# A change to a kernel

A Trainium2 kernel in raw Bass. Each change is traced through the code before it is run; then its result is given, and at the end why.

## The inputs

From the reference program:

~~~python
kernel_name = 'mk_early_fusion_d1_tok_img768_r4_7822e2'
~~~

The reference program's inputs, by name, type and shape:

~~~text
x: float32 [32, 3, 224, 224]
txt: float32 [32, 128, 192]
L0_tok_W_lin: float32 [192, 768]
L0_tok_b_lin: float32 [192]
L0_tok_cls_token: float32 [1, 192]
L0_attn_qkv_w: float32 [3, 192, 192]
L0_attn_c_proj_w: float32 [192, 192]
L0_ffn_shared_gate: float32 [192, 384]
L0_ffn_shared_up: float32 [192, 384]
L0_ffn_shared_down: float32 [384, 192]
L0_ffn_routed_gate: float32 [3, 192, 384]
L0_ffn_routed_up: float32 [3, 192, 384]
L0_ffn_routed_down: float32 [3, 384, 192]
L0_ffn_router_w: float32 [192, 3]
L0_ffn_routing_bias: float32 [3]
~~~

## The kernel

This version passes the check below. Parts that the changes do not touch are left out, as marked.

~~~python
from contextlib import ExitStack
import concourse.bass as bass
from concourse import mybir
F32 = mybir.dt.float32
F32R = mybir.dt.float32r
I32 = mybir.dt.int32
ALU = mybir.AluOpType
ACT = mybir.ActivationFunctionType
AX_X = mybir.AxisListType.X
BATCH, CHANNELS, IMAGE = 32, 3, 224
GRID = 14
PATCH = IMAGE // GRID
PATCH_DIM = CHANNELS * PATCH * PATCH
PATCHES = GRID * GRID
TXT, DIM = 128, 192
HEADS, HEAD_DIM = 12, 16
EXPERTS, INNER = 3, 384
FFNS = EXPERTS + 1
TOKENS = 1 + PATCHES + TXT
LN_EPS, RMS_EPS, ATTN_SCALE = 1e-5, 1.1920928955078125e-07, 0.12
RSQRT_MAGIC = 0x5F3759DF
RSQRT_STEPS = 11
P = 128
KT = PATCH_DIM // P
TILES = 3
# ... lines 26 to 28 left out
COLS = COLS0 + 2 * P
TILE_AT = [0, COLS0, COLS0 + P]
TILE_COLS = [COLS0, P, P]
QK = 2 * DIM
REST = DIM - P
WIDE = DIM + REST
PAIRS = HEADS // 2
GROUP = 4
GROUPS = HEADS // GROUP
SLOT = 32
P_COLS = COLS + 3 * P
W_QKV, W_PROJ, W_FFN = 0, 3 * DIM, 4 * DIM
W_ROUTER = W_FFN + FFNS * 2 * INNER
R_COLS = EXPERTS + EXPERTS % 2
W_ALL = W_ROUTER + R_COLS
CHUNKS = INNER // P
UNITS = FFNS * CHUNKS
PE_ORDER = """
# ... lines 47 to 49 left out
score_a5 value1 gate5 score_b5 norm1_turn0 up5 gate6 norm1_turn1 up6 down2 gate7 value2 up7
y_to_rows0 y_to_rows1 y_to_rows2 gate8 up8 project_qk0 y_to_cols0 y_to_cols1 down3 project_qk1
project_qk2 down4 project_y gate9 up9 gate10 down5 up10 project_v gate11 up11 norm2_turn0
norm2_turn1 down6 router down7
""".split()
ACT_ORDER = """
q_keep0 residual q_keep1 tanh0 q_keep2 tanh1 q_keep3 q_keep4 q_keep5 exp_a0 exp_b0 tanh2 exp_a1
exp_b1 tanh3 exp_b2 exp_a2 exp_b3 exp_a3 norm1_apply tanh4 exp_a4 y_keep0 exp_b4 exp_a5 tanh5
y_keep1 tanh6 exp_b5 tanh7 norm1_hi0 norm1_hi1 y_keep2 tanh8 y_hi0 y_hi1 square tanh9 tanh10
norm2_apply tanh11 v_keep0 v_keep1 norm2_hi0 norm2_hi1 qk_hi0 qk_hi1 lo_copy0 lo_copy1 router_exp
""".split()
DVE_ORDER = """
k_keep0 gate0 k_keep1 k_keep2 up0 k_keep3 k_keep4 gate1 up1 k_keep5 gate2 h0 norm1_stats0 up2
norm1_stats1 norm1_stats2 norm1_newton0 norm1_newton1 norm1_newton2 norm1_newton3 norm1_newton4
norm1_newton5 norm1_newton6 norm1_newton7 norm1_newton8 gate3 sum0 norm1_newton9 norm1_newton10
norm1_newton11 up3 gate4 sum1 up4 gate5 up5 gate6 up6 sum2 norm1_lo0 norm1_lo1 gate7 up7 y_rows
gate8 up8 y_lo0 y_lo1 sum3 rms_sum0 sum4 rms_sum1 h1 rms_newton0 norm2_stats0 rms_newton1
norm2_stats1 rms_newton2 norm2_stats2 gate9 norm2_newton0 norm2_newton1 norm2_newton2 rms_newton3
norm2_newton3 norm2_newton4 rms_newton4 norm2_newton5 norm2_newton6 norm2_newton7 rms_newton5
norm2_newton8 up9 norm2_newton9 rms_newton6 norm2_newton10 sum5 norm2_newton11 gate10 rms_newton7
rotate0 rms_newton8 up10 rotate1 rms_newton9 gate11 rms_newton10 up11 rotate2 norm2_lo0 norm2_lo1
sum6 lo_part0 lo_part1 router_bias_add sum7 router_pick0 router_pick1 router_pick2 router_pick3
router_pick4 router_pick5 router_pick6 router_pick7
""".split()
def named(step):
    name = step.rstrip("0123456789")
    return (name, int(step[len(name):] or 0)) if name != "h" else (step, 0)
class Signal:
    def __init__(self, sem, per_batch):
        self.sem, self.per_batch = sem, per_batch
    def at(self, batch, count):
        return self.per_batch * batch + count
def later(batch):
    return not (isinstance(batch, int) and batch == 0)
def build(nc, xp, txt, w_tok, bias, cls, w_a, w_b, w_down, b_router, rot_cos, rot_sin,
          mask0, mask1, identity, out):
    with ExitStack() as ctx:
        def sb(name, shape, dt=F32):
            return ctx.enter_context(nc.sbuf_tensor(name, shape, dt))
        def signal(name, per_batch):
            return Signal(ctx.enter_context(nc.semaphore(name)), per_batch)
        ident = sb("ident", [P, P])
        ident_r = sb("ident_r", [P, P], F32R)
        bias_rows = sb("bias_rows", [P, DIM])
        router_bias = sb("router_bias", [P, EXPERTS])
        cos_t = sb("cos_t", [P, TILES, HEAD_DIM])
        sin_t = sb("sin_t", [P, TILES, HEAD_DIM // 2])
        causal0 = sb("causal0", [REAL0, COLS0])
        causal1 = sb("causal1", [P, P])
# ... lines 99 to 104 left out
        h0 = sb("h0", [P, TILES, DIM])
# ... lines 106 to 117 left out
        residual = sb("residual", [P, TILES, DIM])
# ... lines 119 to 123 left out
        y_rows = sb("y_rows", [P, TILES, WIDE])
# ... lines 125 to 129 left out
        x_n2 = sb("x_n2", [P, TILES, WIDE])
        xt2 = sb("xt2", [P, 4, COLS], F32R)
        logit = sb("logit", [P, TILES, EXPERTS])
        route = sb("route", [P, 8, TILES, EXPERTS])
# ... lines 134 to 137 left out
        ps = ctx.enter_context(nc.psum_tensor("ps", [P, 8, 512], F32))
        GATE, UP, DOWN = 5, 6, 7
        s_const = ctx.enter_context(nc.semaphore("constants_loaded"))
        RAW = 4
        s_raw = [ctx.enter_context(nc.semaphore(f"raw_weights_{j}_loaded")) for j in range(RAW)]
        s_down = ctx.enter_context(nc.semaphore("raw_down_loaded"))
        s_split = ctx.enter_context(nc.semaphore("weights_split"))
        s_clear = ctx.enter_context(nc.semaphore("buffers_cleared"))
        s_halve = ctx.enter_context(nc.semaphore("down_halved"))
# ... lines 147 to 161 left out
        gate_done = signal("gate_done", UNITS)
        up_done = signal("up_done", UNITS)
        down_done = signal("down_done", 2 * FFNS)
        router_done = signal("router_done", 1)
        res_kept = signal("res_kept", 1)
        n1_applied = signal("n1_applied", 1)
        xt_hi = signal("xt_hi", 2)
# ... lines 169 to 177 left out
        n2_applied = signal("n2_applied", 1)
        xt2_hi = signal("xt2_hi", 2)
        tanh_done = signal("tanh_done", UNITS)
        exp_logit = signal("exp_logit", 1)
# ... lines 182 to 193 left out
        h1_ready = signal("h1_ready", 1)
        n2_ready = signal("n2_ready", 1)
        xt2_lo = signal("xt2_lo", 2)
        logit_ready = signal("logit_ready", 1)
        gate_used = signal("gate_used", UNITS)
        h_ready = signal("h_ready", UNITS)
        summed = signal("summed", 2 * FFNS)
        chain1 = signal("chain1", 3 + RSQRT_STEPS + 2 + RSQRT_STEPS)
        chain2 = signal("chain2", 1 + 3 + RSQRT_STEPS + 8)
        def shaped(view, dims, offset=0):
            return bass.AP(view.tensor, view.offset + offset, [list(view.ap[0]), *dims])
        def f32(view):
            return view.bitcast(F32)
        def hi_lo(a, part):
            first, step = ((0, 2), (0, 3))[a] if part == 0 else ((1, 2), (1, 1))[a]
            return shaped(qk_split[a][:], [[4 * HEAD_DIM, TILES * HEADS], [step * HEAD_DIM, 2], [1, HEAD_DIM]],
                          first * HEAD_DIM)
# ... lines 211 to 215 left out
        def turns(engine, turn):
            turn(-1, True, False, False)
            turn(0, True, True, False)
            turn(1, True, True, True)
            with engine.Fori(2, BATCH - 1) as i:
                turn(i, True, True, True)
            turn(BATCH - 1, False, True, True)
            turn(BATCH, False, False, True)
        @block.sync
        def _(sp):
            sp.dma_start(w_tok_s[:], w_tok).then_inc(s_const, 16)
            sp.dma_start(x_s[:], xp[0]).then_inc(x_loaded.sem, 16)
            sp.dma_start(bias_rows[:], bias.partition_broadcast(P)).then_inc(s_const, 16)
            sp.wait_ge(s_clear, 1)
            sp.dma_start(h0[REAL0 - 1:REAL0, 0, :], cls).then_inc(s_const, 16)
            sp.dma_start(h0[:, 2, :], txt[0]).then_inc(txt_loaded.sem, 16)
            sp.dma_start(ident[:], identity).then_inc(s_const, 16)
            sp.dma_start(cos_t[:], rot_cos).then_inc(s_const, 16)
            sp.dma_start(sin_t[:], rot_sin).then_inc(s_const, 16)
            sp.dma_start(causal0[:], mask0).then_inc(s_const, 16)
            sp.dma_start(causal1[:], mask1).then_inc(s_const, 16)
            sp.dma_start(router_bias[:], b_router.partition_broadcast(P)).then_inc(s_const, 16)
            for j in range(RAW):
                if j >= 2:
                    sp.wait_ge(s_split, 4 * (j - 1))
                sp.dma_start(raw_a[j], w_a[:, j * piece:(j + 1) * piece]).then_inc(s_raw[j], 16)
                sp.dma_start(raw_b[j], w_b[:, j * piece:(j + 1) * piece]).then_inc(s_raw[j], 16)
            sp.dma_start(w_down_s[:], w_down).then_inc(s_down, 16)
            def turn(i, s1, s2, s3):
                b1, b2, b3 = i + 1, i, i - 1
                if s1 and s2:
                    sp.wait_ge(res_kept.sem, res_kept.at(b2, 1))
                    sp.wait_ge(n1_applied.sem, n1_applied.at(b2, 1))
                    sp.dma_start(h0[:, 2, :], txt[b1]).then_inc(txt_loaded.sem, 16)
                if s1 and not (isinstance(i, int) and b1 + 1 >= BATCH):
                    sp.wait_ge(embedded.sem, embedded.at(b1, 2))
                    sp.dma_start(x_s[:], xp[b1 + 1]).then_inc(x_loaded.sem, 16)
                if s3:
                    sp.wait_ge(summed.sem, summed.at(b3, 2 * FFNS))
                    sp.dma_start(out[b3, 1:REAL0, :], o[0:PATCHES0, 0, :]).then_inc(stored.sem, 16)
                    sp.dma_start(out[b3, 0:1, :], o[PATCHES0:REAL0, 0, :]).then_inc(stored.sem, 16)
                    sp.dma_start(out[b3, REAL0:REAL0 + P, :], o[:, 1, :]).then_inc(stored.sem, 16)
                    sp.dma_start(out[b3, REAL0 + P:TOKENS, :], o[:, 2, :]).then_inc(stored.sem, 16)
            turn(-1, True, False, False)
            turn(0, True, True, False)
            turn(1, True, True, True)
            with sp.Fori(2, BATCH - 2) as i:
                turn(i, True, True, True)
            turn(BATCH - 2, True, True, True)
            turn(BATCH - 1, False, True, True)
            turn(BATCH, False, False, True)
            sp.wait_ge(stored.sem, stored.at(BATCH - 1, 64))
        @block.tensor
        def _(pe):
            def mm(dst, lhs, rhs, first, last):
                return nc.tensor.matmul(dst, lhs, rhs, start=first, stop=last)
            def turned(dst, src):
                return nc.tensor.transpose(dst, src, ident[0:src.shape[0], 0:src.shape[0]])
            def tile_cols(t):
                return slice(TILE_AT[t], TILE_AT[t] + TILE_COLS[t])
            def row_cols(t):
                return slice(TILE_AT[t], TILE_AT[t] + P)
            def split_by_rows(dst, act_t, cols, w0, w1):
                w = slice(w0, w1)
                mm(dst, act_t[:, 0, cols], wa_hi[:, w], True, False)
                mm(dst, act_t[:, 0, cols], wa_lo[:, w], False, False)
                mm(dst, act_t[:, 1, cols], wa_hi[:, w], False, False)
                mm(dst, act_t[:, 2, cols], wb[:, w], False, False)
                return mm(dst, act_t[:, 3, cols], wb[:, w], False, True)
            def split_by_cols(dst, act_t, w0):
                w = slice(w0, w0 + P)
                mm(dst, wa_hi[:, w], act_t[:, 0, :], True, False)
                mm(dst, wa_hi[:, w], act_t[:, 1, :], False, False)
                mm(dst, wa_lo[:, w], act_t[:, 0, :], False, False)
                mm(dst, wb[:, w], act_t[:, 2, :], False, False)
                return mm(dst, wb[:, w], act_t[:, 3, :], False, True)
            def turn_rows(half, rows, bank, done):
                for t in range(TILES):
                    last = turned(ps[:, bank + half, tile_cols(t)], rows[0:TILE_COLS[t], t, half * P:half * P + P])
                last.then_inc(done.sem, 1)
            def qk_turn(n, b):
                m, bank = n // 2, n % 4
                if n == 0:
                    pe.wait_ge(qk_hi.sem, qk_hi.at(b, 2))
                    pe.wait_ge(lo_copied.sem, lo_copied.at(b, 2))
                    if later(b):
                        pe.wait_ge(xt2_hi.sem, xt2_hi.at(b - 1, 2))
                        pe.wait_ge(xt2_lo.sem, xt2_lo.at(b - 1, 2))
                if n >= 4:
                    kept = kt_kept if n % 2 else qt_kept
# ... lines 306 to 312 left out
            def embed(t, b, s2):
                if t == 0:
                    pe.wait_ge(x_loaded.sem, x_loaded.at(b, 16))
                    if s2 and later(b - 1):
                        pe.wait_ge(logit_ready.sem, logit_ready.at(b - 2, 1))
                n = [PATCHES0, P][t]
                at = [0, PATCHES0][t]
                for j in range(KT):
                    last = mm(ps[0:n, 4, t * DIM:(t + 1) * DIM], x_s[:, j, at:at + n], w_tok_s[:, j, :], j == 0, j == KT - 1)
                last.then_inc(embedded.sem, 1)
# ... lines 323 to 343 left out
            def value(g, b, s1):
                if g == 0:
                    pe.wait_ge(v_kept.sem, v_kept.at(b, 2))
                    if s1:
                        pe.wait_ge(h0_ready.sem, h0_ready.at(b + 1, 2))
                    else:
                        pe.wait_ge(logit_ready.sem, logit_ready.at(b - 1, 1))
                else:
                    pe.wait_ge(y_kept.sem, y_kept.at(b, g))
                pe.wait_ge(masked_a.sem, masked_a.at(b, 2 * g + 2))
# ... lines 354 to 373 left out
            def project_qk(t, b, s2):
                if t == 0:
                    pe.wait_ge(xt_hi.sem, xt_hi.at(b, 2))
                    pe.wait_ge(xt_lo.sem, xt_lo.at(b, 2))
                    if s2:
                        pe.wait_ge(y_ready.sem, y_ready.at(b - 1, 1))
                split_by_rows(ps[:, t, 0:QK], xt, row_cols(t), W_QKV, W_QKV + QK).then_inc(qk_done.sem, 1)
            def project_v(b, s2):
                if s2:
                    if later(b):
                        pe.wait_ge(h1_ready.sem, h1_ready.at(b - 1, 1))
                for t in range(TILES):
                    last = split_by_rows(ps[:, 3 + t // 2, (t % 2) * DIM:(t % 2 + 1) * DIM], xt, row_cols(t),
                                         W_QKV + QK, W_QKV + 3 * DIM)
                    if t:
                        last.then_inc(v_done.sem, 1)
            def project_y(b):
                pe.wait_ge(yt_hi.sem, yt_hi.at(b, 2))
                pe.wait_ge(yt_lo.sem, yt_lo.at(b, 2))
                for t in range(TILES):
                    last = split_by_rows(ps[:, 3 + t // 2, (t % 2) * DIM:(t % 2 + 1) * DIM], yt, row_cols(t),
                                         W_PROJ, W_PROJ + DIM)
                    if t:
                        last.then_inc(proj_done.sem, 1)
            def router(b):
                pe.wait_ge(xt2_hi.sem, xt2_hi.at(b, 2))
                pe.wait_ge(xt2_lo.sem, xt2_lo.at(b, 2))
                for t in range(TILES):
                    last = split_by_rows(ps[:, 4, t * R_COLS:(t + 1) * R_COLS], xt2, row_cols(t), W_ROUTER, W_ALL)
                last.then_inc(router_done.sem, 1)
            def gate(k, b):
                if k == 0:
                    pe.wait_ge(xt2_hi.sem, xt2_hi.at(b, 2))
                    pe.wait_ge(xt2_lo.sem, xt2_lo.at(b, 2))
                if k or later(b):
                    pe.wait_ge(gate_used.sem, gate_used.at(b, k))
                w = W_FFN + (k // CHUNKS) * 2 * INNER + (k % CHUNKS) * P
                split_by_cols(ps[:, GATE, 0:COLS], xt2, w).then_inc(gate_done.sem, 1)
            def up(k, b):
                if k == 0:
                    pe.wait_ge(xt2_hi.sem, xt2_hi.at(b, 2))
                    pe.wait_ge(xt2_lo.sem, xt2_lo.at(b, 2))
                if k or later(b):
                    pe.wait_ge(h_ready.sem, h_ready.at(b, k))
                w = W_FFN + (k // CHUNKS) * 2 * INNER + (k % CHUNKS) * P + INNER
                split_by_cols(ps[:, UP, 0:COLS], xt2, w).then_inc(up_done.sem, 1)
            def down(n, b):
                e = n // 2
                if n % 2 == 0:
                    pe.wait_ge(h_ready.sem, h_ready.at(b, CHUNKS * (e + 1)))
                if n or later(b):
                    pe.wait_ge(summed.sem, summed.at(b, n))
                for t in ([0, 1] if n % 2 == 0 else [2]):
                    for c in range(CHUNKS):
                        last = mm(ps[:, DOWN, (t % 2) * DIM:(t % 2 + 1) * DIM], ht[:, e % 2, c, row_cols(t)],
                                  w_down_s[:, CHUNKS * e + c, :], c == 0, c == CHUNKS - 1)
                last.then_inc(down_done.sem, 1)
            def turn(i, s1, s2, s3):
                b1, b2, b3 = i + 1, i, i - 1
                for name in PE_ORDER:
                    step, k = named(name)
                    if step == "qk_turn" and s2:
                        qk_turn(k, b2)
                    if step == "embed" and s1:
                        embed(k, b1, s2)
                    if step == "score_a" and s2:
                        score_a(k, b2)
                    if step == "score_b" and s2:
                        score_b(k, b2)
                    if step == "value" and s2:
                        value(k, b2, s1)
                    if step == "norm1_turn" and s1:
                        pe.wait_ge(n1_applied.sem, n1_applied.at(b1, 1))
                        if s2:
                            pe.wait_ge(exp0_done.sem, exp0_done.at(b2, PAIRS))
                        turn_rows(k, x_n, 0, n1_turned)
                    if step == "y_to_rows" and s2:
                        y_to_rows(k, b2, s1)
                    if step == "y_to_cols" and s2:
                        pe.wait_ge(y_ready.sem, y_ready.at(b2, 1))
                        turn_rows(k, y_rows, 3, yt_turned)
                    if step == "project_y" and s2:
                        project_y(b2)
                    if step == "project_qk" and s1:
                        project_qk(k, b1, s2)
                    if step == "project_v" and s1:
                        project_v(b1, s2)
                    if step == "router" and s2:
                        router(b2)
                    if step == "norm2_turn" and s2:
                        pe.wait_ge(n2_applied.sem, n2_applied.at(b2, 1))
                        if s1:
                            pe.wait_ge(v_kept.sem, v_kept.at(b1, 2))
                        turn_rows(k, x_n2, 3, n2_turned)
                    if step == "gate" and s3:
                        gate(k, b3)
                    if step == "up" and s3:
                        up(k, b3)
                    if step == "down" and s3:
                        down(k, b3)
            pe.wait_ge(s_const, 16 * 9)
            pe.wait_ge(s_split, 4 * RAW)
            pe.wait_ge(s_halve, 2)
            turns(pe, turn)
        @block.scalar
        def _(act):
            def copy(dst, src):
                return nc.scalar.activation(dst, src, ACT.Copy)
            def apply_norm(dst, src, coef):
                for t in range(TILES):
                    for a, z in ((0, 0), (P, REST)):
                        last = nc.scalar.activation(dst[:, t, a + z:DIM + z], src[:, t, a:DIM], ACT.Identity,
                                                    bias=coef[:, 3, t:t + 1], scale=coef[:, 0, t:t + 1])
                return last
            def turn(i, s1, s2, s3):
                b1, b2, b3 = i + 1, i, i - 1
                for name in ACT_ORDER:
                    step, k = named(name)
                    if step == "residual" and s2:
                        act.wait_ge(h0_ready.sem, h0_ready.at(b2, 2))
                        act.wait_ge(txt_loaded.sem, txt_loaded.at(b2, 16))
                        if later(b2):
                            act.wait_ge(h1_ready.sem, h1_ready.at(b2 - 1, 1))
                        copy(residual[:], h0[:]).then_inc(res_kept.sem, 1)
                    if step == "norm1_apply" and s1:
                        act.wait_ge(n1_ready.sem, n1_ready.at(b1, 1))
                        if later(b1):
                            act.wait_ge(n1_turned.sem, n1_turned.at(b1 - 1, 2))
                        apply_norm(x_n, h0, rstd).then_inc(n1_applied.sem, 1)
                    if step == "norm1_hi" and s1:
                        if later(b1):
# ... lines 505 to 560 left out
                    if step == "norm2_apply" and s2:
                        act.wait_ge(n2_ready.sem, n2_ready.at(b2, 1))
                        if later(b2):
                            act.wait_ge(n2_turned.sem, n2_turned.at(b2 - 1, 2))
                        apply_norm(x_n2, h1, rstd2).then_inc(n2_applied.sem, 1)
                    if step == "norm2_hi" and s2:
                        if s3:
                            act.wait_ge(up_done.sem, up_done.at(b3, UNITS))
                        act.wait_ge(n2_turned.sem, n2_turned.at(b2, k + 1))
                        copy(xt2[:, 2 * k, :], ps[:, 3 + k, 0:COLS]).then_inc(xt2_hi.sem, 1)
                    if step == "router_exp" and s2:
                        act.wait_ge(logit_ready.sem, logit_ready.at(b2, 1))
                        nc.scalar.activation(route[:, 0], logit[:], ACT.Exp, scale=-1.0).then_inc(exp_logit.sem, 1)
                    if step == "tanh" and s3:
                        act.wait_ge(gate_done.sem, gate_done.at(b3, k + 1))
                        if k or later(b3):
                            act.wait_ge(gate_used.sem, gate_used.at(b3, k))
                        nc.scalar.activation(tanh_g[:], ps[:, GATE, 0:COLS], ACT.Tanh, scale=0.5).then_inc(tanh_done.sem, 1)
            turns(act, turn)
        @block.gpsimd
        def _(pool):
            def mask_a(p, b):
                slot = (2 * p) % (2 * GROUP)
                pool.wait_ge(exp0_done.sem, exp0_done.at(b, p + 1))
                d0 = probs[0:REAL0, slot:slot + 2, 0:COLS0]
                nc.gpsimd.tensor_tensor(d0, d0, shaped(causal0[:], [[0, 2], [1, COLS0]]), ALU.mult).then_inc(masked_a.sem, 1)
            def mask_b(p, b):
                slot = (2 * p) % (2 * GROUP)
                pool.wait_ge(exp1_done.sem, exp1_done.at(b, p + 1))
                d1 = probs[:, slot:slot + 2, COLS:P_COLS]
                d1 = shaped(d1, [[P_COLS, 2], [2 * P, 2], [1, P]])
                nc.gpsimd.tensor_tensor(d1, d1, shaped(causal1[:], [[0, 2], [0, 2], [1, P]]), ALU.mult).then_inc(masked_b.sem, 1)
            def turn(i, s1, s2, s3):
                if s2:
                    for p in range(PAIRS):
                        mask_a(p, i)
                        mask_b(p, i)
            turns(pool, turn)
        @block.vector
        def _(dve):
            v = nc.vector
            steps = {chain1: 0, chain2: 0}
            def link(chain, instruction):
                steps[chain] += 1
                instruction.then_inc(chain.sem, 1)
            def chained(chain, b):
                if steps[chain] or later(b):
                    dve.wait_ge(chain.sem, chain.at(b, steps[chain]))
            def rsqrt_step(n, chain, b, x, y, tmp):
                chained(chain, b)
# ... lines 611 to 629 left out
            def norm_newton(n, chain, b, mv, coef, ready):
                if n < RSQRT_STEPS:
                    rsqrt_step(n, chain, b, coef[:, 1, :], coef[:, 0, :], coef[:, 2, :])
                else:
                    chained(chain, b)
                    v.scalar_tensor_tensor(out=coef[:, 3, :], in0=mv[:, :, 0], scalar=-1.0, in1=coef[:, 0, :],
                                           op0=ALU.mult, op1=ALU.mult).then_inc(ready.sem, 1)
            def keep_low(h, dst, src_bank, hi_signal, b, lo_signal):
                dve.wait_ge(hi_signal.sem, hi_signal.at(b, h + 1))
                v.tensor_tensor(dst[:, 2 * h + 1, :], ps[:, src_bank + h, 0:COLS], f32(dst[:, 2 * h, :]),
                                ALU.subtract).then_inc(lo_signal.sem, 1)
# ... lines 641 to 649 left out
            def rotate(part, b):
# ... lines 651 to 663 left out
                if part == 1:
                    r = shaped(rotated[:], [[HEAD_DIM, TILES * 2 * HEADS], [half, 2], [1, quarter]])
                    cr = crossed[:].rearrange("p t h (a d) -> p (t h) a d", a=2)
                    dve.wait_ge(banks_read.sem, banks_read.at(b, 1))
                    v.tensor_tensor(r, r, cr, ALU.add).then_inc(rot_added.sem, 1)
                if part == 2:
                    dve.wait_ge(rot_added.sem, rot_added.at(b, 1))
# ... lines 671 to 679 left out
            def lo_part(a, b):
                dve.wait_ge(qk_hi.sem, qk_hi.at(b, a + 1))
                hi, lo = f32(hi_lo(a, 0)), hi_lo(a, 1)
                v.tensor_tensor(lo[:, :, 0], normed[a][:], hi[:, :, 0], ALU.subtract).then_inc(qk_lo.sem, 1)
            def router_bias_add(b):
                bias3 = shaped(router_bias[:], [[0, TILES], [1, EXPERTS]])
                raw_logits = shaped(ps[:, 4, 0:1], [[R_COLS, TILES], [1, EXPERTS]])
                dve.wait_ge(router_done.sem, router_done.at(b, 1))
                v.tensor_tensor(logit[:], raw_logits, bias3, ALU.add).then_inc(logit_ready.sem, 1)
            def router_pick(n, b):
                s = [route[:, 2, :, e] for e in range(EXPERTS)]
                keep = [route[:, 3, :, e] for e in range(EXPERTS)]
                m = [route[:, 4, :, e] for e in range(EXPERTS)]
                if n == 0:
                    dve.wait_ge(exp_logit.sem, exp_logit.at(b, 1))
                    link(chain2, v.tensor_scalar(route[:, 1], route[:, 0], 1.0, None, ALU.add))
                    return
                chained(chain2, b)
                if n == 1:
                    link(chain2, v.reciprocal(route[:, 2], route[:, 1]))
                elif n == 2:
                    v.tensor_tensor(m[0], s[1], s[2], ALU.min)
                    v.tensor_tensor(m[1], s[1], s[0], ALU.is_gt)
                    v.tensor_tensor(m[2], s[0], s[1], ALU.min)
                    link(chain2, v.tensor_tensor(keep[1], s[1], s[2], ALU.is_ge))
                elif n == 3:
                    v.tensor_tensor(keep[0], s[0], m[0], ALU.is_ge)
                    v.tensor_tensor(keep[1], keep[1], m[1], ALU.max)
                    link(chain2, v.tensor_tensor(keep[2], s[2], m[2], ALU.is_gt))
                elif n == 4:
                    link(chain2, v.tensor_tensor(route[:, 5], route[:, 2], route[:, 3], ALU.mult))
                elif n == 5:
                    link(chain2, v.tensor_reduce(route[:, 4, :, 0], route[:, 5], AX_X, ALU.add))
                elif n == 6:
                    link(chain2, v.reciprocal(route[:, 4, :, 1], route[:, 4, :, 0]))
                else:
                    total = shaped(route[:, 4, :, 1:2], [[EXPERTS, TILES], [0, EXPERTS]])
                    link(chain2, v.tensor_tensor(route[:, 6], route[:, 5], total, ALU.mult))
            def gate(k, b):
                if k or later(b):
                    dve.wait_ge(h_ready.sem, h_ready.at(b, k))
                dve.wait_ge(tanh_done.sem, tanh_done.at(b, k + 1))
                v.scalar_tensor_tensor(out=gated[:], in0=tanh_g[:], scalar=1.0, in1=ps[:, GATE, 0:COLS],
                                       op0=ALU.add, op1=ALU.mult).then_inc(gate_used.sem, 1)
            def up(k, b):
                dve.wait_ge(up_done.sem, up_done.at(b, k + 1))
                dve.wait_ge(gate_used.sem, gate_used.at(b, k + 1))
                v.tensor_tensor(ht[:, (k // CHUNKS) % 2, k % CHUNKS, :], gated[:], ps[:, UP, 0:COLS],
                                ALU.mult).then_inc(h_ready.sem, 1)
            def sum_up(n, b):
                e = n // 2
                dve.wait_ge(down_done.sem, down_done.at(b, n + 1))
                if n == 0:
                    if later(b):
                        dve.wait_ge(stored.sem, stored.at(b - 1, 64))
                tiles = [0, 1] if n % 2 == 0 else [2]
                if e:
                    dve.wait_ge(summed.sem, summed.at(b, n - 1))
                for t in tiles:
                    d = ps[:, DOWN, (t % 2) * DIM:(t % 2 + 1) * DIM]
                    if e == 0:
                        last = v.tensor_tensor(o[:, t, :], d, h1[:, t, :], ALU.add)
                    else:
                        last = v.scalar_tensor_tensor(out=o[:, t, :], in0=d, scalar=route[:, 6, t, e - 1:e],
                                                      in1=o[:, t, :], op0=ALU.mult, op1=ALU.add)
                last.then_inc(summed.sem, 1)
            def turn(i, s1, s2, s3):
                b1, b2, b3 = i + 1, i, i - 1
                steps[chain1] = steps[chain2] = 0
                for name in DVE_ORDER:
                    step, k = named(name)
                    if step == "k_keep" and s2:
# ... lines 752 to 756 left out
                    if step == "h0" and s1:
# ... lines 758 to 760 left out
                        for t, n in enumerate((PATCHES0, P)):
                            v.tensor_tensor(h0[0:n, t, :], ps[0:n, 4, t * DIM:(t + 1) * DIM], bias_rows[0:n, :],
                                            ALU.add).then_inc(h0_ready.sem, 1)
                    if step == "norm1_stats" and s1 and k:
                        norm_stats(k, chain1, b1, stats, mean_var, rstd)
# ... lines 766 to 811 left out
                    elif step == "norm2_stats" and s2:
                        dve.wait_ge(h1_ready.sem, h1_ready.at(b2, 1))
                        if later(b2):
                            dve.wait_ge(n2_applied.sem, n2_applied.at(b2 - 1, 1))
                        for t in range(TILES):
                            last = v.bn_stats(stats2[:, t, :], h1[:, t, :])
                        link(chain2, last)
                    if step == "norm2_newton" and s2:
                        norm_newton(k, chain2, b2, mean_var2, rstd2, n2_ready)
                    if step == "norm2_lo" and s2:
                        keep_low(k, xt2, 3, xt2_hi, b2, xt2_lo)
                    if step == "router_bias_add" and s2:
                        router_bias_add(b2)
                    if step == "router_pick" and s2:
                        router_pick(k, b2)
                    if step == "gate" and s3:
                        gate(k, b3)
                    if step == "up" and s3:
                        up(k, b3)
                    if step == "sum" and s3:
                        sum_up(k, b3)
                assert not s1 or steps[chain1] == chain1.per_batch, steps[chain1]
                assert not s2 or steps[chain2] == chain2.per_batch, steps[chain2]
            v.memset(h0[:], 0.0).then_inc(s_clear, 1)
            v.memset(v_ones[:], 1.0)
            for j in range(RAW):
                w = slice(j * piece, (j + 1) * piece)
# ... lines 839 to 842 left out
                v.tensor_tensor(wa_lo[:, w], raw_a[j], f32(wa_hi[:, w]), ALU.subtract).then_inc(s_split, 1)
                v.tensor_tensor(wb[REST:P, w], raw_b[j][REST:P], f32(wb[REST:P, w]), ALU.subtract).then_inc(s_split, 1)
            dve.wait_ge(s_down, 16)
            v.tensor_scalar(w_down_s[:], w_down_s[:], 0.5, None, ALU.mult).then_inc(s_halve, 1)
            dve.wait_ge(s_const, 16 * 9)
            v.tensor_copy(ident_r[:], ident[:]).then_inc(s_halve, 1)
            dve.wait_ge(s_split, 4 * RAW)
            turns(dve, turn)
def kernel(x, txt, L0_tok_W_lin, L0_tok_b_lin, L0_tok_cls_token, L0_attn_qkv_w, L0_attn_c_proj_w,
# ... lines 852 to 856 left out
    x, txt = np.asarray(x), np.asarray(txt)
    xp = x.reshape(BATCH, CHANNELS, GRID, PATCH, GRID, PATCH).transpose(0, 1, 3, 5, 2, 4)
    xp = xp.reshape(BATCH, KT, P, PATCHES).transpose(0, 2, 1, 3)
    w_tok = np.asarray(L0_tok_W_lin).T.reshape(KT, P, DIM).transpose(1, 0, 2)
    qkv = np.asarray(L0_attn_qkv_w).transpose(2, 0, 1).reshape(DIM, 3 * DIM)
    proj = np.asarray(L0_attn_c_proj_w).T
    gates = [np.asarray(L0_ffn_shared_gate), *np.asarray(L0_ffn_routed_gate)]
    ups = [np.asarray(L0_ffn_shared_up), *np.asarray(L0_ffn_routed_up)]
    w = np.concatenate([qkv, proj, *[a for pair in zip(gates, ups) for a in pair],
                        np.asarray(L0_ffn_router_w), np.zeros((DIM, R_COLS - EXPERTS), np.float32)], axis=1)
    w_a, w_b = w[:P], np.concatenate([w[P:], w[P:]], axis=0)
    downs = np.concatenate([np.asarray(L0_ffn_shared_down)[None], np.asarray(L0_ffn_routed_down)], axis=0)
    w_down = downs.reshape(UNITS, P, DIM).transpose(1, 0, 2)
    row = np.arange(P)
# ... lines 871 to 875 left out
    rot_cos = np.concatenate([half_cos, half_cos], axis=2)
    rot_sin = np.concatenate([sin, -sin], axis=2)
# ... lines 878 to 880 left out
    sent = {
        "xp": xp, "txt": txt, "w_tok": w_tok, "bias": np.asarray(L0_tok_b_lin).reshape(1, DIM),
        "cls": np.asarray(L0_tok_cls_token), "w_a": w_a, "w_b": w_b, "w_down": w_down,
        "b_router": np.asarray(L0_ffn_routing_bias).reshape(1, EXPERTS),
        "rot_cos": rot_cos, "rot_sin": rot_sin, "mask0": mask0, "mask1": mask1,
        "identity": np.eye(P, dtype=np.float32),
    }
    nc = bacc.Bacc("TRN2", target_bir_lowering=False, num_devices=1)
    arrays, args = {}, {}
    for name, a in sent.items():
        a = np.ascontiguousarray(a)
        arrays[f"in_{name}"] = a
        args[name] = nc.dram_tensor(f"in_{name}", a.shape, mybir.dt.from_np(a.dtype), kind="ExternalInput").ap()
    for name in ("bias", "b_router"):
        args[name] = args[name][0]
    out = nc.dram_tensor("out_0", (BATCH, TOKENS, DIM), F32, kind="ExternalOutput").ap()
    build(nc, out=out, **args)
# ... lines 898 to 900 left out
~~~

## The check

Each version is built for the chip and then run in the instruction-level simulator with its race detector on. The run must end, and the outputs must be finite and agree with the reference within bounds. A version can fail by a data race, a semaphore race, a deadlock, NaN or inf, wrong values, a read of memory that it has not written, or a refusal by the build. The simulator fills memory that was never written with NaN and refuses most reads of bytes that still belong to an earlier tile.

## Change 1, to the kernel above

~~~diff
--- before.py
+++ after.py
@@ -38,9 +38,7 @@
 SLOT = 32
 P_COLS = COLS + 3 * P
 W_QKV, W_PROJ, W_FFN = 0, 3 * DIM, 4 * DIM
-W_ROUTER = W_FFN + FFNS * 2 * INNER
-R_COLS = EXPERTS + EXPERTS % 2
-W_ALL = W_ROUTER + R_COLS
+W_ALL = W_FFN + FFNS * 2 * INNER
 CHUNKS = INNER // P
 UNITS = FFNS * CHUNKS
 PE_ORDER = """
@@ -50,26 +48,26 @@
 score_a5 value1 gate5 score_b5 norm1_turn0 up5 gate6 norm1_turn1 up6 down2 gate7 value2 up7
 y_to_rows0 y_to_rows1 y_to_rows2 gate8 up8 project_qk0 y_to_cols0 y_to_cols1 down3 project_qk1
 project_qk2 down4 project_y gate9 up9 gate10 down5 up10 project_v gate11 up11 norm2_turn0
-norm2_turn1 down6 router down7
+norm2_turn1 down6 down7
 """.split()
 ACT_ORDER = """
-q_keep0 residual q_keep1 tanh0 q_keep2 tanh1 q_keep3 q_keep4 q_keep5 exp_a0 exp_b0 tanh2 exp_a1
+q_keep0 residual q_keep1 tanh0 q_keep2 tanh1 q_keep3 q_keep4 q_keep5 exp_a0 exp_b0 tanh2 router_exp exp_a1
 exp_b1 tanh3 exp_b2 exp_a2 exp_b3 exp_a3 norm1_apply tanh4 exp_a4 y_keep0 exp_b4 exp_a5 tanh5
 y_keep1 tanh6 exp_b5 tanh7 norm1_hi0 norm1_hi1 y_keep2 tanh8 y_hi0 y_hi1 square tanh9 tanh10
-norm2_apply tanh11 v_keep0 v_keep1 norm2_hi0 norm2_hi1 qk_hi0 qk_hi1 lo_copy0 lo_copy1 router_exp
+norm2_apply tanh11 v_keep0 v_keep1 norm2_hi0 norm2_hi1 qk_hi0 qk_hi1 lo_copy0 lo_copy1
 """.split()
 DVE_ORDER = """
-k_keep0 gate0 k_keep1 k_keep2 up0 k_keep3 k_keep4 gate1 up1 k_keep5 gate2 h0 norm1_stats0 up2
+k_keep0 gate0 k_keep1 k_keep2 up0 k_keep3 k_keep4 gate1 up1 k_keep5 router_sum gate2 h0 norm1_stats0 up2
 norm1_stats1 norm1_stats2 norm1_newton0 norm1_newton1 norm1_newton2 norm1_newton3 norm1_newton4
 norm1_newton5 norm1_newton6 norm1_newton7 norm1_newton8 gate3 sum0 norm1_newton9 norm1_newton10
-norm1_newton11 up3 gate4 sum1 up4 gate5 up5 gate6 up6 sum2 norm1_lo0 norm1_lo1 gate7 up7 y_rows
+norm1_newton11 up3 router_pick0 gate4 router_pick1 sum1 router_pick2 up4 router_pick3
+gate5 router_pick4 up5 router_pick5 gate6 router_pick6 up6 router_pick7 sum2 norm1_lo0 norm1_lo1 gate7 up7 y_rows
 gate8 up8 y_lo0 y_lo1 sum3 rms_sum0 sum4 rms_sum1 h1 rms_newton0 norm2_stats0 rms_newton1
 norm2_stats1 rms_newton2 norm2_stats2 gate9 norm2_newton0 norm2_newton1 norm2_newton2 rms_newton3
 norm2_newton3 norm2_newton4 rms_newton4 norm2_newton5 norm2_newton6 norm2_newton7 rms_newton5
 norm2_newton8 up9 norm2_newton9 rms_newton6 norm2_newton10 sum5 norm2_newton11 gate10 rms_newton7
 rotate0 rms_newton8 up10 rotate1 rms_newton9 gate11 rms_newton10 up11 rotate2 norm2_lo0 norm2_lo1
-sum6 lo_part0 lo_part1 router_bias_add sum7 router_pick0 router_pick1 router_pick2 router_pick3
-router_pick4 router_pick5 router_pick6 router_pick7
+sum6 lo_part0 lo_part1 sum7
 """.split()
 def named(step):
     name = step.rstrip("0123456789")
@@ -81,7 +79,7 @@
         return self.per_batch * batch + count
 def later(batch):
     return not (isinstance(batch, int) and batch == 0)
-def build(nc, xp, txt, w_tok, bias, cls, w_a, w_b, w_down, b_router, rot_cos, rot_sin,
+def build(nc, xp, txt, w_tok, bias, cls, w_a, w_b, w_down, w_router, b_router, rot_cos, rot_sin,
           mask0, mask1, identity, out):
     with ExitStack() as ctx:
         def sb(name, shape, dt=F32):
@@ -92,6 +90,10 @@
         ident_r = sb("ident_r", [P, P], F32R)
         bias_rows = sb("bias_rows", [P, DIM])
         router_bias = sb("router_bias", [P, EXPERTS])
+        router_w = sb("router_w", [P, EXPERTS, DIM])
+        routed = sb("routed", [P, TILES, EXPERTS, DIM])
+        folded = sb("folded", [P, TILES, EXPERTS, DIM // 2])
+        folded2 = sb("folded2", [P, TILES, EXPERTS, DIM // 4])
         cos_t = sb("cos_t", [P, TILES, HEAD_DIM])
         sin_t = sb("sin_t", [P, TILES, HEAD_DIM // 2])
         causal0 = sb("causal0", [REAL0, COLS0])
@@ -162,7 +164,6 @@
         gate_done = signal("gate_done", UNITS)
         up_done = signal("up_done", UNITS)
         down_done = signal("down_done", 2 * FFNS)
-        router_done = signal("router_done", 1)
         res_kept = signal("res_kept", 1)
         n1_applied = signal("n1_applied", 1)
         xt_hi = signal("xt_hi", 2)
@@ -194,12 +195,15 @@
         h1_ready = signal("h1_ready", 1)
         n2_ready = signal("n2_ready", 1)
         xt2_lo = signal("xt2_lo", 2)
+        routed_by = signal("routed_by", 3)
+        logit_summed = signal("logit_summed", 1)
         logit_ready = signal("logit_ready", 1)
         gate_used = signal("gate_used", UNITS)
         h_ready = signal("h_ready", UNITS)
         summed = signal("summed", 2 * FFNS)
         chain1 = signal("chain1", 3 + RSQRT_STEPS + 2 + RSQRT_STEPS)
-        chain2 = signal("chain2", 1 + 3 + RSQRT_STEPS + 8)
+        chain2 = signal("chain2", 1 + 3 + RSQRT_STEPS)
+        chain3 = signal("chain3", 8)
         def shaped(view, dims, offset=0):
             return bass.AP(view.tensor, view.offset + offset, [list(view.ap[0]), *dims])
         def f32(view):
@@ -235,6 +239,7 @@
             sp.dma_start(causal0[:], mask0).then_inc(s_const, 16)
             sp.dma_start(causal1[:], mask1).then_inc(s_const, 16)
             sp.dma_start(router_bias[:], b_router.partition_broadcast(P)).then_inc(s_const, 16)
+            sp.dma_start(router_w[:], w_router.partition_broadcast(P)).then_inc(s_const, 16)
             for j in range(RAW):
                 if j >= 2:
                     sp.wait_ge(s_split, 4 * (j - 1))
@@ -313,8 +318,6 @@
             def embed(t, b, s2):
                 if t == 0:
                     pe.wait_ge(x_loaded.sem, x_loaded.at(b, 16))
-                    if s2 and later(b - 1):
-                        pe.wait_ge(logit_ready.sem, logit_ready.at(b - 2, 1))
                 n = [PATCHES0, P][t]
                 at = [0, PATCHES0][t]
                 for j in range(KT):
@@ -346,8 +349,6 @@
                     pe.wait_ge(v_kept.sem, v_kept.at(b, 2))
                     if s1:
                         pe.wait_ge(h0_ready.sem, h0_ready.at(b + 1, 2))
-                    else:
-                        pe.wait_ge(logit_ready.sem, logit_ready.at(b - 1, 1))
                 else:
                     pe.wait_ge(y_kept.sem, y_kept.at(b, g))
                 pe.wait_ge(masked_a.sem, masked_a.at(b, 2 * g + 2))
@@ -395,12 +396,6 @@
                                          W_PROJ, W_PROJ + DIM)
                     if t:
                         last.then_inc(proj_done.sem, 1)
-            def router(b):
-                pe.wait_ge(xt2_hi.sem, xt2_hi.at(b, 2))
-                pe.wait_ge(xt2_lo.sem, xt2_lo.at(b, 2))
-                for t in range(TILES):
-                    last = split_by_rows(ps[:, 4, t * R_COLS:(t + 1) * R_COLS], xt2, row_cols(t), W_ROUTER, W_ALL)
-                last.then_inc(router_done.sem, 1)
             def gate(k, b):
                 if k == 0:
                     pe.wait_ge(xt2_hi.sem, xt2_hi.at(b, 2))
@@ -458,8 +453,6 @@
                         project_qk(k, b1, s2)
                     if step == "project_v" and s1:
                         project_v(b1, s2)
-                    if step == "router" and s2:
-                        router(b2)
                     if step == "norm2_turn" and s2:
                         pe.wait_ge(n2_applied.sem, n2_applied.at(b2, 1))
                         if s1:
@@ -471,7 +464,7 @@
                         up(k, b3)
                     if step == "down" and s3:
                         down(k, b3)
-            pe.wait_ge(s_const, 16 * 9)
+            pe.wait_ge(s_const, 16 * 10)
             pe.wait_ge(s_split, 4 * RAW)
             pe.wait_ge(s_halve, 2)
             turns(pe, turn)
@@ -562,14 +555,17 @@
                         act.wait_ge(n2_ready.sem, n2_ready.at(b2, 1))
                         if later(b2):
                             act.wait_ge(n2_turned.sem, n2_turned.at(b2 - 1, 2))
+                            act.wait_ge(routed_by.sem, routed_by.at(b2 - 1, 1))
                         apply_norm(x_n2, h1, rstd2).then_inc(n2_applied.sem, 1)
                     if step == "norm2_hi" and s2:
                         if s3:
                             act.wait_ge(up_done.sem, up_done.at(b3, UNITS))
                         act.wait_ge(n2_turned.sem, n2_turned.at(b2, k + 1))
                         copy(xt2[:, 2 * k, :], ps[:, 3 + k, 0:COLS]).then_inc(xt2_hi.sem, 1)
-                    if step == "router_exp" and s2:
-                        act.wait_ge(logit_ready.sem, logit_ready.at(b2, 1))
+                    if step == "router_exp" and s3:
+                        act.wait_ge(logit_ready.sem, logit_ready.at(b3, 1))
+                        if later(b3):
+                            act.wait_ge(chain3.sem, chain3.at(b3 - 1, 8))
                         nc.scalar.activation(route[:, 0], logit[:], ACT.Exp, scale=-1.0).then_inc(exp_logit.sem, 1)
                     if step == "tanh" and s3:
                         act.wait_ge(gate_done.sem, gate_done.at(b3, k + 1))
@@ -590,16 +586,33 @@
                 d1 = probs[:, slot:slot + 2, COLS:P_COLS]
                 d1 = shaped(d1, [[P_COLS, 2], [2 * P, 2], [1, P]])
                 nc.gpsimd.tensor_tensor(d1, d1, shaped(causal1[:], [[0, 2], [0, 2], [1, P]]), ALU.mult).then_inc(masked_b.sem, 1)
+            def router(b):
+                pool.wait_ge(n2_applied.sem, n2_applied.at(b, 1))
+                x = shaped(x_n2[:], [[WIDE, TILES], [0, EXPERTS], [1, P]])
+                w = shaped(router_w[:], [[0, TILES], [DIM, EXPERTS], [1, P]])
+                nc.gpsimd.tensor_tensor(routed[:, :, :, 0:P], x, w, ALU.mult)
+                x = shaped(x_n2[:], [[WIDE, TILES], [0, EXPERTS], [1, REST]], P)
+                w = shaped(router_w[:], [[0, TILES], [DIM, EXPERTS], [1, REST]], P)
+                nc.gpsimd.tensor_tensor(routed[:, :, :, P:DIM], x, w, ALU.mult).then_inc(routed_by.sem, 1)
+                pool.wait_ge(routed_by.sem, routed_by.at(b, 1))
+                nc.gpsimd.tensor_tensor(folded[:], routed[:, :, :, 0:DIM // 2], routed[:, :, :, DIM // 2:DIM],
+                                        ALU.add).then_inc(routed_by.sem, 1)
+                if later(b):
+                    pool.wait_ge(logit_ready.sem, logit_ready.at(b - 1, 1))
+                pool.wait_ge(routed_by.sem, routed_by.at(b, 2))
+                nc.gpsimd.tensor_tensor(folded2[:], folded[:, :, :, 0:DIM // 4], folded[:, :, :, DIM // 4:DIM // 2],
+                                        ALU.add).then_inc(routed_by.sem, 1)
             def turn(i, s1, s2, s3):
                 if s2:
                     for p in range(PAIRS):
                         mask_a(p, i)
                         mask_b(p, i)
+                    router(i)
             turns(pool, turn)
         @block.vector
         def _(dve):
             v = nc.vector
-            steps = {chain1: 0, chain2: 0}
+            steps = {chain1: 0, chain2: 0, chain3: 0}
             def link(chain, instruction):
                 steps[chain] += 1
                 instruction.then_inc(chain.sem, 1)
@@ -681,40 +694,43 @@
                 dve.wait_ge(qk_hi.sem, qk_hi.at(b, a + 1))
                 hi, lo = f32(hi_lo(a, 0)), hi_lo(a, 1)
                 v.tensor_tensor(lo[:, :, 0], normed[a][:], hi[:, :, 0], ALU.subtract).then_inc(qk_lo.sem, 1)
-            def router_bias_add(b):
+            def router_sum(b):
                 bias3 = shaped(router_bias[:], [[0, TILES], [1, EXPERTS]])
-                raw_logits = shaped(ps[:, 4, 0:1], [[R_COLS, TILES], [1, EXPERTS]])
-                dve.wait_ge(router_done.sem, router_done.at(b, 1))
-                v.tensor_tensor(logit[:], raw_logits, bias3, ALU.add).then_inc(logit_ready.sem, 1)
+                dve.wait_ge(routed_by.sem, routed_by.at(b, 3))
+                if later(b):
+                    dve.wait_ge(exp_logit.sem, exp_logit.at(b - 1, 1))
+                v.tensor_reduce(logit[:], folded2[:], AX_X, ALU.add).then_inc(logit_summed.sem, 1)
+                dve.wait_ge(logit_summed.sem, logit_summed.at(b, 1))
+                v.tensor_tensor(logit[:], logit[:], bias3, ALU.add).then_inc(logit_ready.sem, 1)
             def router_pick(n, b):
                 s = [route[:, 2, :, e] for e in range(EXPERTS)]
                 keep = [route[:, 3, :, e] for e in range(EXPERTS)]
                 m = [route[:, 4, :, e] for e in range(EXPERTS)]
                 if n == 0:
                     dve.wait_ge(exp_logit.sem, exp_logit.at(b, 1))
-                    link(chain2, v.tensor_scalar(route[:, 1], route[:, 0], 1.0, None, ALU.add))
+                    link(chain3, v.tensor_scalar(route[:, 1], route[:, 0], 1.0, None, ALU.add))
                     return
-                chained(chain2, b)
+                chained(chain3, b)
                 if n == 1:
-                    link(chain2, v.reciprocal(route[:, 2], route[:, 1]))
+                    link(chain3, v.reciprocal(route[:, 2], route[:, 1]))
                 elif n == 2:
                     v.tensor_tensor(m[0], s[1], s[2], ALU.min)
                     v.tensor_tensor(m[1], s[1], s[0], ALU.is_gt)
                     v.tensor_tensor(m[2], s[0], s[1], ALU.min)
-                    link(chain2, v.tensor_tensor(keep[1], s[1], s[2], ALU.is_ge))
+                    link(chain3, v.tensor_tensor(keep[1], s[1], s[2], ALU.is_ge))
                 elif n == 3:
                     v.tensor_tensor(keep[0], s[0], m[0], ALU.is_ge)
                     v.tensor_tensor(keep[1], keep[1], m[1], ALU.max)
-                    link(chain2, v.tensor_tensor(keep[2], s[2], m[2], ALU.is_gt))
+                    link(chain3, v.tensor_tensor(keep[2], s[2], m[2], ALU.is_gt))
                 elif n == 4:
-                    link(chain2, v.tensor_tensor(route[:, 5], route[:, 2], route[:, 3], ALU.mult))
+                    link(chain3, v.tensor_tensor(route[:, 5], route[:, 2], route[:, 3], ALU.mult))
                 elif n == 5:
-                    link(chain2, v.tensor_reduce(route[:, 4, :, 0], route[:, 5], AX_X, ALU.add))
+                    link(chain3, v.tensor_reduce(route[:, 4, :, 0], route[:, 5], AX_X, ALU.add))
                 elif n == 6:
-                    link(chain2, v.reciprocal(route[:, 4, :, 1], route[:, 4, :, 0]))
+                    link(chain3, v.reciprocal(route[:, 4, :, 1], route[:, 4, :, 0]))
                 else:
                     total = shaped(route[:, 4, :, 1:2], [[EXPERTS, TILES], [0, EXPERTS]])
-                    link(chain2, v.tensor_tensor(route[:, 6], route[:, 5], total, ALU.mult))
+                    link(chain3, v.tensor_tensor(route[:, 6], route[:, 5], total, ALU.mult))
             def gate(k, b):
                 if k or later(b):
                     dve.wait_ge(h_ready.sem, h_ready.at(b, k))
@@ -733,6 +749,8 @@
                     if later(b):
                         dve.wait_ge(stored.sem, stored.at(b - 1, 64))
                 tiles = [0, 1] if n % 2 == 0 else [2]
+                if n == 2:
+                    dve.wait_ge(chain3.sem, chain3.at(b, 8))
                 if e:
                     dve.wait_ge(summed.sem, summed.at(b, n - 1))
                 for t in tiles:
@@ -745,7 +763,7 @@
                 last.then_inc(summed.sem, 1)
             def turn(i, s1, s2, s3):
                 b1, b2, b3 = i + 1, i, i - 1
-                steps[chain1] = steps[chain2] = 0
+                steps[chain1] = steps[chain2] = steps[chain3] = 0
                 for name in DVE_ORDER:
                     step, k = named(name)
                     if step == "k_keep" and s2:
@@ -820,10 +838,10 @@
                         norm_newton(k, chain2, b2, mean_var2, rstd2, n2_ready)
                     if step == "norm2_lo" and s2:
                         keep_low(k, xt2, 3, xt2_hi, b2, xt2_lo)
-                    if step == "router_bias_add" and s2:
-                        router_bias_add(b2)
-                    if step == "router_pick" and s2:
-                        router_pick(k, b2)
+                    if step == "router_sum" and s3:
+                        router_sum(b3)
+                    if step == "router_pick" and s3:
+                        router_pick(k, b3)
                     if step == "gate" and s3:
                         gate(k, b3)
                     if step == "up" and s3:
@@ -832,6 +850,7 @@
                         sum_up(k, b3)
                 assert not s1 or steps[chain1] == chain1.per_batch, steps[chain1]
                 assert not s2 or steps[chain2] == chain2.per_batch, steps[chain2]
+                assert not s3 or steps[chain3] == chain3.per_batch, steps[chain3]
             v.memset(h0[:], 0.0).then_inc(s_clear, 1)
             v.memset(v_ones[:], 1.0)
             for j in range(RAW):
@@ -844,7 +863,7 @@
                 v.tensor_tensor(wb[REST:P, w], raw_b[j][REST:P], f32(wb[REST:P, w]), ALU.subtract).then_inc(s_split, 1)
             dve.wait_ge(s_down, 16)
             v.tensor_scalar(w_down_s[:], w_down_s[:], 0.5, None, ALU.mult).then_inc(s_halve, 1)
-            dve.wait_ge(s_const, 16 * 9)
+            dve.wait_ge(s_const, 16 * 10)
             v.tensor_copy(ident_r[:], ident[:]).then_inc(s_halve, 1)
             dve.wait_ge(s_split, 4 * RAW)
             turns(dve, turn)
@@ -862,8 +881,7 @@
     proj = np.asarray(L0_attn_c_proj_w).T
     gates = [np.asarray(L0_ffn_shared_gate), *np.asarray(L0_ffn_routed_gate)]
     ups = [np.asarray(L0_ffn_shared_up), *np.asarray(L0_ffn_routed_up)]
-    w = np.concatenate([qkv, proj, *[a for pair in zip(gates, ups) for a in pair],
-                        np.asarray(L0_ffn_router_w), np.zeros((DIM, R_COLS - EXPERTS), np.float32)], axis=1)
+    w = np.concatenate([qkv, proj, *[a for pair in zip(gates, ups) for a in pair]], axis=1)
     w_a, w_b = w[:P], np.concatenate([w[P:], w[P:]], axis=0)
     downs = np.concatenate([np.asarray(L0_ffn_shared_down)[None], np.asarray(L0_ffn_routed_down)], axis=0)
     w_down = downs.reshape(UNITS, P, DIM).transpose(1, 0, 2)
@@ -881,6 +899,7 @@
     sent = {
         "xp": xp, "txt": txt, "w_tok": w_tok, "bias": np.asarray(L0_tok_b_lin).reshape(1, DIM),
         "cls": np.asarray(L0_tok_cls_token), "w_a": w_a, "w_b": w_b, "w_down": w_down,
+        "w_router": np.asarray(L0_ffn_router_w).T.reshape(1, EXPERTS * DIM),
         "b_router": np.asarray(L0_ffn_routing_bias).reshape(1, EXPERTS),
         "rot_cos": rot_cos, "rot_sin": rot_sin, "mask0": mask0, "mask1": mask1,
         "identity": np.eye(P, dtype=np.float32),
@@ -891,7 +910,7 @@
         a = np.ascontiguousarray(a)
         arrays[f"in_{name}"] = a
         args[name] = nc.dram_tensor(f"in_{name}", a.shape, mybir.dt.from_np(a.dtype), kind="ExternalInput").ap()
-    for name in ("bias", "b_router"):
+    for name in ("bias", "b_router", "w_router"):
         args[name] = args[name][0]
     out = nc.dram_tensor("out_0", (BATCH, TOKENS, DIM), F32, kind="ExternalOutput").ap()
     build(nc, out=out, **args)
~~~

### Trace

1. The hunks, in order.
- `W_ROUTER` and `R_COLS` go; `W_ALL` becomes 768 + 3072 = 3840, was 3844.
- Orders: PE loses `router`. ACT's `router_exp` moves after `tanh2`. DVE gains `router_sum` before `gate2`, and `router_pick0..7` move before `sum2`.
- `build` gains `w_router`, with SBUF `router_w`, `routed`, `folded`, `folded2`.
- `router_done` goes; `routed_by` (3), `logit_summed` (1) and `chain3` (8) arrive; `chain2` drops 8.
- A tenth constant DMA; the two waits become `16 * 10`.
- PE: two `logit_ready` waits and `router` go.
- ACT: `norm2_apply` gains a `routed_by` wait; `router_exp` runs on b3 with a `chain3` wait.
- Pool: `router(i)` follows the masks.
- DVE: `router_sum`, picks on `chain3`, a wait in `sum_up` at n == 2, resets and asserts.
- Host: router columns leave `w`; `w_router` is sent as (1, 576).

2. Weights. `piece` is defined in an unprinted line. 3840 divides by `RAW` = 4 into 960, and 3844 gave 961. The last FFN unit, k = 11, begins at 768 + 3·768 + 2·128 = 3328 for the gate and 3712 for up, ending at 3840. No slice passes `W_ALL`.

3. Constants. The DMAs on `s_const` are w_tok, bias, cls, identity, cos, sin, mask0, mask1, b_router and w_router: ten, total 160. Does Pool read `router_w` too early? Pool waits `n2_applied`, which ACT raises after `n2_ready`, which DVE raises only after its own wait for 160. The data has landed.

4. The broadcast DMA. Source is `partition_broadcast` of a 576-vector; destination is [128, 3, 192], also 576 contiguous floats per partition. Transposing (192, 3) to (3, 192) puts expert e at e·192, as `[DIM, EXPERTS]` steps expect. Whether the builder wants equal ranks is not visible; byte counts agree.

5. Operands on Pool. `x_n2` rows are `WIDE` = 256. `apply_norm` writes 0:192 from the source, then 192:256 from source 128:192. Pool reads 0:128 and, at offset 128, 64 more: columns 128:192, real values rather than the duplicate. The patterns have three free dims, the same number as `mask_b` uses, and all are SBUF, so the PSUM ban on GpSimd is untouched. Folding 192 gives 96, then 48; `tensor_reduce` over 48 gives [128, 3, 3], the shape of `logit`. All bytes are written first: 0:128 and 128:192 of `routed`, all of `folded`, all of `folded2`.

6. Pool ordering, b = 0: both multiplies issue, the second increments `routed_by` to 1, and the fold waits for 1. Is the unsignalled first multiply finished? The Trainium skill's GPSIMD engine reference says a core starts the next instruction after finishing its share of the previous one, and that completion needs all eight cores with writes drained. Signal 1 therefore covers both. Reads stay on the same partitions, with waits at 1 and 2 besides. For b = 5 the waits are 16 and 17, and the final value is 18 = `at(5, 3)`.

7. Reuse across batches. `routed` at b+1 overwrites what the fold of b read; Pool already waited for that fold. `folded` at b+1 overwrites what the second fold of b read: Pool waits `n2_applied(b+1)`, whose chain passes DVE work in turn b+1 after `router_sum(b)`, which waited `routed_by.at(b, 3)`. `folded2` waits `logit_ready(b-1)`; that increment follows the reduce on DVE and a wait for `logit_summed`. `x_n2` is overwritten only after `routed_by.at(b2 - 1, 1)` as well as `n2_turned`. Each closes.

8. `logit` and `route`. The reduce waits `exp_logit(b-1)`; the bias add waits `logit_summed(b)`, so the same-engine read after write is signalled. `router_exp(b)` waits `logit_ready(b)` and `chain3.at(b-1, 8)`, so `route[:, 0]` is no longer being read. Pick 0 waits `exp_logit`; picks 1 to 7 wait counts 1 to 7; `sum2` waits 8b + 8. `sum0` and `sum1` have e = 0 and read no route. Next turn's pick 7 overwrites `route[:, 6]` after `sum0` has waited `stored` of the earlier batch, so the reading sums ended.

9. Counts. `chain3` links 8 per turn. `chain2` keeps 1, 3 and 11 = 15; `norm_stats` is unprinted, but the eight removed links equal the eight subtracted. At turn 0, s3 is false and no router step runs on DVE; at turn 32, b3 = 31 runs and Pool finished its router in turn 31.

10. A cycle? In turn i, DVE reaches `router_sum(i-1)` needing Pool's router from turn i-1, which needs `n2_applied(i-1)` and `logit_ready(i-2)`, both from turn i-1. ACT passes `tanh2` needing DVE `gate1`, which precedes `router_sum`; `router_exp` then needs `router_sum`, which precedes `gate2`. `router_pick0` needs only `router_exp`. Pool `router(i)` needs `logit_ready(i-1)`, early in turn i. Masks of turn i+1 queue behind it without being needed by `norm2_apply(i)`. No loop appears.

11. Removed waits. The `logit_ready` wait in `embed` also covered bank 4 after `norm2_turn1`, since old `router` waited `xt2_hi` and `xt2_lo`. What remains? `qk_turn(0, i)` waits both at `at(i-1, 2)`, meaning ACT and DVE left banks 3 and 4. Where `embed` stands relative to `qk_turn0` is in the unprinted PE lines. DVE places `h0` after all `k_keep`, which fits `embed` later, but this is not proof. `gate0`, if before it, carries the same waits. For `value` in turn 31, `qk_turn0` in the same turn must come before the attention result, so that closes. On PE `xt2` is now read only by gate and up, and `norm2_hi` waits all 12 `up_done`; no router read remains to protect.

12. Padding rows. `apply_norm` used all 128 rows of tile 0. The new logits read `x_n2` rows that ACT writes in full, so no unwritten bytes arise; their values come from `h1`, already fed to `bn_stats` and `o`.

13. Space. Additions are 2304 + 6912 + 3456 + 1728 = 14400 bytes per partition, minus 48 for the three weight buffers. The total cannot be formed from printed lines.

14. Weighing. No certain fault was found. Remaining exposures are the unprinted place of `embed` after `qk_turn0`, SBUF room, and the rank of the broadcast DMA. The riskiest new access is ACT's rewrite of `x_n2` against Pool's reads, closed by `act.wait_ge(routed_by.sem, routed_by.at(b2 - 1, 1))`. The forecast is a pass.

Verdict before the run: it passes the check (chance of passing: 83 in 100).

### Result

The version passed the check. It also gave the right result on a Trainium2 chip.

## Why change 1 passed

A near version failed with a data race:

~~~text
RaceCondition: Single-core race (core 0)
READ(route) without proper synchronization with prior op WRITE(route) which is DVE instruction #205, but this READ is only synchronized with DVE instructions through #203.
Prior Instruction I-3263 : DVE TensorTensor wait:S[chain3]>=7 out=[dt.float32@route_set+54:[[72, 128], [1, 9]]] in=[dt.float32@route_set+45:[[72, 128], [1, 9]], dt.float32@route_set+37:[[72, 128], [3, 3], [0, 3]]] op=AluOpType.mult  update:S[chain3]++1
[cut]
~~~

From that version to this one:

~~~diff
--- before.py
+++ after.py
@@ -750,4 +750,6 @@
                         dve.wait_ge(stored.sem, stored.at(b - 1, 64))
                 tiles = [0, 1] if n % 2 == 0 else [2]
+                if n == 2:
+                    dve.wait_ge(chain3.sem, chain3.at(b, 8))
                 if e:
                     dve.wait_ge(summed.sem, summed.at(b, n - 1))
~~~

The easiest place to break is the read of `route[:, 6, t, e - 1:e]` in `sum_up`. `DVE_ORDER` now puts `router_pick7` directly before `sum2`, and both run for b3. Pick 7 writes `route[:, 6]`. `sum2` is the first sum with e = 1, so it reads column 0 as a scalar operand.

Its other waits do not cover pick 7: `down_done` count 3 rests on `h_ready` count 6, and `summed.at(b, 1)` means `sum0`. The line that covers it is `dve.wait_ge(chain3.sem, chain3.at(b, 8))`; `sum3` to `sum7` follow it.

The near version lacks that line. Its message names the write by `wait:S[chain3]>=7`, `op=AluOpType.mult` and nine outputs at `route_set+54`, which is `route[:, 6]`: pick 7, DVE #205. The read is likely that of `sum2`. Coverage through #203 fits pick 6, whose increment pick 7 had waited for, with `up6` between.

In the first kernel the picks ended the previous turn. Later DVE waits, such as `gate_used.at(b, k + 1)` in `up`, observed newer DVE increments before `sum2`.

The rule comes from the message, and the Trainium skill's VectorE page agrees: the DRAIN does not make a same-engine read after write safe, and a [P,1] scalar operand was measured stale. The near version on a chip: not run.

The trace in hindsight. The forecast was right. Step 8 decided it with "`sum2` waits 8b + 8", and then noted that `sum0` and `sum1` read no route. It did not say that `router_pick7` now stands directly before `sum2`, and step 14 ranked the `x_n2` rewrite as riskiest instead. Steps 2, 9, 11 and 13 touched left-out lines: `piece`, `norm_stats`, the place of `embed`, and the space total. The pass settles that the build has room and accepts the broadcast DMA, and that the checker finds no race on bank 4.

To carry over. When a producer chain moves next to its consumer on the Vector queue, check that the consumer waits for the chain's last count, because the instructions that used to lie between them may have carried the only covering waits.
